# Uneven adjacency-packing schedule over an eight-slot row-word ring, with per-bank release of the attention accumulators and the word copy split between ScalarE and VectorE

A Trainium2 kernel in raw Bass, reviewed for correctness before it was run.

## The reference

~~~python
import numpy as np
import jax
import jax.numpy as jnp
def _softmax(x, axis=-1):
    return jax.nn.softmax(x, axis=axis)
def _gelu(x):
    return jax.nn.gelu(x, approximate=True)
def _silu(x):
    return jax.nn.silu(x)
def _sigmoid(x):
    return jax.nn.sigmoid(x)
def _layernorm(x, axis=-1, eps=1e-05):
    m = jnp.mean(x, axis=axis, keepdims=True)
    v = jnp.var(x, axis=axis, keepdims=True)
    return (x - m) / jnp.sqrt(v + eps)
def _scatter_add(tgt, idx, src, axis=0):
    return tgt.at[idx].add(src)
def _segment_sum(src, seg, n):
    return jax.ops.segment_sum(src, seg, n)
kernel_name = 'mk_adj_resnorm_d2_adj_r2_df4b3c'
def setup_inputs(seed: int=0):
    np.random.seed(seed)
    _w = jnp.asarray
    def _rec_inputs():
        import jax
        import jax.numpy as jnp
        _gk = jax.random.key(seed)
        x = -0.0002928 + 1 * jax.random.normal(jax.random.fold_in(_gk, 1), (4096, 256), jnp.float32)
        _a = jax.random.bernoulli(jax.random.fold_in(_gk, 2), 0.00195312, (4096, 4096))
        adj = _a.astype(jnp.int32)
        return (x, adj)
    x, adj = _rec_inputs()
    def _L0_gnn_setup():
        import jax, jax.numpy as jnp
        import numpy as np
        EPS = 1e-08
        key = jax.random.key(seed)
        k1, k2, k3 = jax.random.split(key, 3)
        N, IN_DIM, OUT_DIM = (4096, 256, 256)
        h = jax.random.normal(k1, (N, IN_DIM), dtype=jnp.float32)
        adj = jax.random.randint(k2, (N, N), 0, 2, dtype=jnp.int32)
        W = jax.random.normal(k3, (OUT_DIM, IN_DIM), dtype=jnp.float32) * (1.0 / np.sqrt(IN_DIM))
        return {'h': h, 'adj': adj, 'W': W}
    _L0_gnn_all = _L0_gnn_setup()
    _L0_gnn_in = {k: v for k, v in _L0_gnn_all.items() if k in ('W',)}
    del _L0_gnn_all
    def _L1_gnn_setup():
        import jax, jax.numpy as jnp
        import numpy as np
        N, D_IN, D_OUT = (4096, 256, 256)
        key = jax.random.key(seed)
        ks = jax.random.split(key, 8)
        scale_in = 1.0 / np.sqrt(D_IN)
        scale_cat = 1.0 / np.sqrt(2 * D_OUT)
        return {'x': jax.random.normal(ks[0], (N, D_IN), dtype=jnp.float32), 'adj': jax.random.randint(ks[1], (N, N), 0, 2, dtype=jnp.int32), 'W_self': jax.random.uniform(ks[2], (D_IN, D_OUT), jnp.float32, -scale_in, scale_in), 'b_self': jax.random.uniform(ks[3], (D_OUT,), jnp.float32, -scale_in, scale_in), 'W_nb': jax.random.uniform(ks[4], (D_IN, D_OUT), jnp.float32, -scale_in, scale_in), 'b_nb': jax.random.uniform(ks[5], (D_OUT,), jnp.float32, -scale_in, scale_in), 'W_comb': jax.random.uniform(ks[6], (2 * D_OUT, D_OUT), jnp.float32, -scale_cat, scale_cat), 'b_comb': jax.random.uniform(ks[7], (D_OUT,), jnp.float32, -scale_cat, scale_cat)}
    _L1_gnn_all = _L1_gnn_setup()
    _L1_gnn_in = {k: v for k, v in _L1_gnn_all.items() if k in ('W_self', 'b_self', 'W_nb', 'b_nb', 'W_comb', 'b_comb')}
    del _L1_gnn_all
    return {'x': x, 'adj': adj, 'L0_gnn_W': _L0_gnn_in['W'], 'L1_gnn_W_self': _L1_gnn_in['W_self'], 'L1_gnn_b_self': _L1_gnn_in['b_self'], 'L1_gnn_W_nb': _L1_gnn_in['W_nb'], 'L1_gnn_b_nb': _L1_gnn_in['b_nb'], 'L1_gnn_W_comb': _L1_gnn_in['W_comb'], 'L1_gnn_b_comb': _L1_gnn_in['b_comb']}
def reference(x, adj, L0_gnn_W, L1_gnn_W_self, L1_gnn_b_self, L1_gnn_W_nb, L1_gnn_b_nb, L1_gnn_W_comb, L1_gnn_b_comb):
    import jax
    import jax.numpy as jnp
    def _L0_gnn_ref(h, adj, W):
        import jax, jax.numpy as jnp
        import numpy as np
        EPS = 1e-08
        Wh = h @ W.T
        N = Wh.shape[0]
        norms = jnp.linalg.norm(Wh, axis=1, keepdims=True)
        sim = Wh @ Wh.T / (norms * norms.T + EPS)
        mask = (adj > 0) | jnp.eye(N, dtype=bool)
        sim_masked = jnp.where(mask, sim, -jnp.inf)
        alpha = jax.nn.softmax(sim_masked, axis=1)
        return alpha @ Wh
    def _L1_gnn_ref(x, adj, W_self, b_self, W_nb, b_nb, W_comb, b_comb):
        import jax, jax.numpy as jnp
        import numpy as np
        N, D_IN, D_OUT = (4096, 256, 256)
        mask = (adj > 0).astype(x.dtype)
        deg = jnp.sum(mask, axis=1, keepdims=True)
        agg = mask @ x / jnp.maximum(deg, 1.0)
        self_f = x @ W_self + b_self
        nb_f = agg @ W_nb + b_nb
        combined = jnp.concatenate([self_f, nb_f], axis=-1)
        out = combined @ W_comb + b_comb
        return jax.nn.relu(out)
    x = _layernorm(x + _L0_gnn_ref(x, adj, L0_gnn_W), axis=-1)
    x = _layernorm(x + _L1_gnn_ref(x, adj, L1_gnn_W_self, L1_gnn_b_self, L1_gnn_W_nb, L1_gnn_b_nb, L1_gnn_W_comb, L1_gnn_b_comb), axis=-1)
    return x
_drawn_inputs = setup_inputs
def setup_inputs(seed=0):
    import zlib
    import numpy as np
    out = dict(_drawn_inputs(seed))
    spreads = {}
    factors = {'L1_gnn_b_self': 6.224, 'L1_gnn_b_nb': 5.27, 'L1_gnn_b_comb': 3.169}
    for name, (base, spread) in spreads.items():
        noise = np.random.default_rng([zlib.crc32(name.encode()), seed]).standard_normal(out[name].shape)
        drawn = base * np.exp(spread * noise) if base else spread * noise
        out[name] = jnp.asarray(drawn.astype(out[name].dtype))
    for name, factor in factors.items():
        out[name] = (out[name] * factor).astype(out[name].dtype)
    return out
~~~

## The kernel before

This version passed the check below.

Parts that the change does not touch are left out, as marked.

~~~python
import concourse.bass as bass
from concourse import mybir
from contextlib import ExitStack
import math
N, D, P = 4096, 256, 128
KD = D // P
NT = N // P
SUB = 4
SW = SUB * P
NS = N // SW
BITS = 8
NC = NT // BITS
UNITS = BITS // 2
UPS = NC * UNITS
QUARTER = N // 4
VW = 2 * D + 2
LOW = D + 2
EPS_SIM = 1e-8
EPS_LN = 1e-5
SIM_SCALE = 1024.0
VAL_TOP = 8192.0
X1_SCALE = 2048.0
MASK_ONE = 2.0
EXP_BIAS = -1.0 + 13.0 * math.log(2.0)
def gnn_kernel(nc, x, adj, w0, w_self, b_self, w_nb, b_nb, w_comb, b_comb, out):
    f32, f16, bf16 = mybir.dt.float32, mybir.dt.float16, mybir.dt.bfloat16
    u16, u8, i32 = mybir.dt.uint16, mybir.dt.uint8, mybir.dt.int32
    ALU, ACT, AX = mybir.AluOpType, mybir.ActivationFunctionType, mybir.AxisListType
    ds = bass.ds
    ctx = ExitStack()
    with ctx:
        def sb(name, shape, dt):
            return ctx.enter_context(nc.sbuf_tensor(name, shape, dt))
        def sem(name):
            return ctx.enter_context(nc.semaphore(name))
        X = sb("X", [P, NT, D], f32)
        similar = sb("similar", [P, 2, KD, N], f16)
        values = sb("values", [P, NT, VW], f16)
        words = sb("words", [P, NS, NC, SW], u16)
        mask = sb("mask", [P, BITS, SW], u16)
        adj_in = sb("adj_in", [P, 2, QUARTER], i32)
        bits = sb("bits", [P, 2, QUARTER], bf16)
        pair = sb("pair", [P, 2, SW], bf16)
        exps_split = sb("exps_split", [P, 2, 2, SUB, 2, P], f16)
        mirror_in = sb("mirror_in", [P, 2, 2, 2, SW], f16)
        row_words = sb("row_words", [P, SUB, SW], bf16)
        Ph = sb("Ph", [P, UNITS, 2, SW], f16)
        Pl = sb("Pl", [P, UNITS, 2, SW], f16)
        M1 = sb("M1", [P, KD, D], f32)
        M2 = sb("M2", [P, KD, D], f32)
        bias = sb("bias", [P, D], f32)
        ident32 = sb("ident32", [P, P], f32)
        ident16 = sb("ident16", [P, P], f16)
        identb = sb("identb", [P, P], bf16)
        diag2 = sb("diag2", [P, P], f16)
        sign_junk = sb("sign_junk", [P, QUARTER], u8)
# ... lines 57 to 62 left out
        big = sb("big", [P, 4], f32)
        exp_bias = sb("exp_bias", [P, 1], f32)
        degree = sb("degree", [P, NT, 4], f32)
        rdeg = sb("rdeg", [P, NT], f32)
        rsum = sb("rsum", [P, SUB], f32)
        stats = sb("stats", [P, SUB, 6], f32)
        mean_sum, mean_gap, gap2, squares, mean = (
            sb(n, [P, SUB], f32) for n in ("mean_sum", "mean_gap", "gap2", "squares", "mean"))
        rstd = sb("rstd", [P, SUB], f32)
        stage = sb("stage", [P, SUB, D], f32)
        Wh = words[:, :, :, :].rearrange("p s c w -> p (s c w)").bitcast(f32).rearrange(
            "p (t d) -> p t d", d=D)
        wst = Ph[:, :, :, :].rearrange("p q k w -> p (q k w)").bitcast(f32).rearrange(
            "p (a d) -> p a d", d=D)
        w0_in, wself_in, wnb_in, wcomb_in = (
            wst[:, 0:2, :], wst[:, 2:4, :], wst[:, 4:6, :], mixed[:, :, :])
        wstT = Pl[:, :, :, :].rearrange("p q k w -> p (q k w)").bitcast(f32).rearrange(
            "p (a d) -> p a d", d=D)
        w0T, wselfT, wnbT = wstT[:, 0:2, :], wstT[:, 2:4, :], wstT[:, 4:6, :]
# ... lines 82 to 99 left out
        ps = ctx.enter_context(nc.psum_tensor("ps", [P, 8, 512], f32))
# ... lines 101 to 105 left out
        kept = nc.dram_tensor("kept_exps", (NS, NC, NS, NC, P, 2, P), f16, kind="Internal").ap()
# ... lines 107 to 117 left out
        ut_done, ut_copied = sem("unit_transposed"), sem("unit_copied")
        top_done, max_done, all_max, scale_done, vscale_done = (
            sem("row_max_done"), sem("max_done"), sem("all_max"), sem("scale_done"), sem("vscale_done"))
        vh_done, vl_done = sem("values_high"), sem("values_low")
        adj_ready = [sem("adj_ready0"), sem("adj_ready1")]
        bits_done, deg_done = sem("bits_done"), sem("deg_done")
        pairs_done, sums_done = sem("pairs_done"), sem("sums_done")
        kept_done = {b: sem(f"kept_done{b}") for b in range(1, NS)}
        mirror_ready = {b: sem(f"mirror_ready{b}") for b in range(NS - 1)}
        words_t, words_stored = sem("words_transposed"), sem("words_stored")
        unpacked, diag_done = sem("unpacked"), sem("diag_done")
        sims, exps, highs, lows, masked, attended = (
            sem("sims"), sem("exps"), sem("highs"), sem("lows"), sem("masked"), sem("attended"))
        rs_done, rs_scaled, attn_read = sem("rsum_done"), sem("rsum_scaled"), sem("attn_read")
        st_done, parts_done, var_done, rstd_done = (
            sem("stats_done"), sem("moment_parts"), sem("variance_done"), sem("rstd_done"))
        deg_sum, deg_max, rdeg_done = sem("deg_sum"), sem("deg_max"), sem("rdeg_done")
        x1_hi, x1_split = sem("x1_high"), sem("x1_split")
        mask_ready, mask_used = sem("mask_ready"), sem("mask_used")
# ... lines 137 to 141 left out
        block = ctx.enter_context(nc.Block())
        def since(eng, s, v):
            if not (isinstance(v, int) and v <= 0):
                eng.wait_ge(s, v)
        def pair_of(k):
            return UNITS - 1 - k % UNITS
# ... lines 148 to 153 left out
        def last_in_buffer(s, c, k):
            if k >= 2:
                return s, c, k - 2
            if isinstance(c, int) and c == 0:
                s, c = s - 1, NC
            if s < 0:
                return None
            return s, c - 1, max(i for i in (k, k + 2) if computed(s, i))
        def units_computed(s):
            return sum(1 for k in range(UNITS) if computed(s, k))
        def computed_before(s, c, k):
            return NC * sum(units_computed(i) for i in range(s)) + units_computed(s) * c + k
        VALUE_ORDER = [0] + list(range(NS - 1, 0, -1))
        def value_groups(k):
            return [(at, g) for at, g in enumerate(VALUE_ORDER)
                    if (g // 2 == pair_of(k) if g else k == 0)]
        def values_split(k):
            return sum(len(value_groups(i)) for i in range(k + 1))
        def computed_until(s, c, k):
            before = last_in_buffer(s, c, k)
            return computed_before(*before) + 1 if before else 0
        def unit_at(s, c, k):
            return UPS * s + UNITS * c + k
        def quarter(tile, r):
            return 4 * tile + r + 1
        @block.sync
        def _(sp):
            xv = x.rearrange("(t p) d -> p t d", p=P)
            def load_adj(tile, r):
                sp.dma_start(adj_in[:, r % 2, :],
                             adj[ds(tile * P, P), r * QUARTER:(r + 1) * QUARTER]).then_inc(adj_ready[r % 2], 16)
            def next_adj(tile, r):
                sp.wait_ge(bits_done, quarter(tile, r))
                load_adj(tile if r < 2 else tile + 1, (r + 2) % 4)
            def stage_x(g, odd):
                since(sp, xt_done, g - 1)
                sp.dma_start(x_stage[odd], xv[:, ds(g * SUB, SUB), :]).then_inc(staged[odd], 16)
            stage_x(0, 0)
            stage_x(1, 1)
# ... lines 193 to 201 left out
            def load_mirror(s, c, k):
                for kk in mirrored(s, k):
                    b = 2 * pair_of(k) + kk
                    since(sp, masked, unit_at(s, c, k) - 1)
                    sp.wait_ge(kept_done[s], 16 * NC * s)
                    sp.dma_start_transpose(
                        mirror_in[:, k % 2, kk, :, :],
                        kept[b, ds(c, 1), s, :, :, :, :].rearrange("o r p h n -> (o r p) (h n)")).then_inc(
                            mirror_ready[b], 16)
            def keep_exps(s, c, k):
                for kk in computed(s, k):
                    b = 2 * pair_of(k) + kk
                    if b > s:
                        sp.wait_ge(lows, computed_before(s, c, k) + 1)
                        sp.dma_start(kept[s, :, b, ds(c, 1), :, :, :].rearrange("t o p h n -> p t (o h n)"),
                                     exps_split[:, k % 2, kk, :, :, :].rearrange("p t h n -> p t (h n)")).then_inc(
                                         kept_done[b], 16)
            def traffic(s, c):
                end = isinstance(c, int) and c == NC - 1
                if s == 0:
                    some = NT // NC
                    sp.dma_start(X[:, ds(c * some, some), :], xv[:, ds(c * some, some), :]).then_inc(x_in, 16)
                for k in range(UNITS):
                    if k + 2 < UNITS:
                        load_mirror(s, c, k + 2)
                    elif not end:
                        load_mirror(s, c + 1, k - 2)
                    elif s + 1 < NS:
                        load_mirror(s + 1, 0, k - 2)
                    if s + 1 < NS and not (s + 2 == NS and end and k >= 2):
                        next_adj(SUB * (s + 1) + c, k)
                    keep_exps(s, c, k)
            for s in range(NS):
                with sp.Fori(0, NC - 1) as c:
                    traffic(s, c)
                traffic(s, NC - 1)
            def stage_x1(s):
                sp.dma_start(stage[:, :, :], X[:, ds(s * SUB, SUB), :]).then_inc(staged[0], 16)
            def store(s):
                sp.wait_ge(ln_done, NS + s + 1)
                sp.dma_start(out[ds(s * SW, SW), :].rearrange("(t p) d -> p t d", p=P),
                             result).then_inc(stored, 16)
            sp.wait_ge(ln_done, NS)
            stage_x1(0)
            with sp.Fori(1, NS) as s:
                sp.wait_ge(x1t_done, s)
                stage_x1(s)
                store(s - 1)
            store(NS - 1)
            sp.wait_ge(stored, 16 * NS)
        @block.gpsimd
        def _(pool):
# ... lines 254 to 277 left out
        def _(pe):
# ... lines 279 to 345 left out
            def similarities(s, c, k):
# ... lines 347 to 349 left out
                for kk in computed(s, k):
                    jb = NC * (2 * pair_of(k) + kk) + c
                    terms = [(hj, hi, d) for hj, hi in ((0, 0), (0, 1), (1, 0)) for d in range(KD)]
                    for i, (hj, hi, d) in enumerate(terms):
                        last = nc.tensor.matmul(sim_ps[k % 2][:, kk * SW:(kk + 1) * SW],
                                                similar[:, hj, d, ds(jb * P, P)],
                                                similar[:, hi, d, s * SW:(s + 1) * SW],
                                                start=(i == 0), stop=(i == len(terms) - 1))
                last.then_inc(sims, 1)
            def attend(s, c, k):
                n = unit_at(s, c, k)
                first = isinstance(c, int) and c == 0 and k == 0
                end = isinstance(c, int) and c == NC - 1 and k == UNITS - 1
                pe.wait_ge(masked, n + 1)
                if s == 0 and isinstance(c, int) and c == 0:
                    pe.wait_ge(vl_done, values_split(k))
                if first:
                    since(pe, attn_read, s)
                for kk in range(2):
                    jb = NC * (2 * pair_of(k) + kk) + c
                    row = values[:, ds(jb, 1), :].rearrange("p o w -> p (o w)")
                    for t in range(SUB):
                        hi = Ph[:, k, kk, t * P:(t + 1) * P]
                        lo = Pl[:, k, kk, t * P:(t + 1) * P]
                        nc.tensor.matmul(out_ps[:, t, 0:D + 1], hi, row[:, 0:D + 1],
                                         start=first and kk == 0, stop=False, skip_group_check=True)
                        nc.tensor.matmul(out_ps[:, t, 0:D], hi, row[:, LOW:LOW + D],
                                         start=False, stop=False, skip_group_check=True)
                        last = nc.tensor.matmul(out_ps[:, t, 0:D + 1], lo, row[:, 0:D + 1],
                                                start=False, stop=end and kk == 1, skip_group_check=True)
                last.then_inc(attended, 1)
            def transpose_words(s):
                pe.wait_ge(sums_done, 3 * SUB * (s + 1))
                since(pe, masked, UPS * s)
                for t in range(SUB):
                    for c in range(NC):
                        last = nc.tensor.transpose(word_ps[:, c * SW + t * P:c * SW + (t + 1) * P],
                                                   row_words[:, t, c * P:(c + 1) * P], identb[:])
                last.then_inc(words_t, 1)
            def attention_tile(s, begin):
                if begin:
                    pe.wait_ge(ut_copied, NS)
                else:
                    attend(s - 1, NC - 1, UNITS - 2)
                similarities(s, 0, 0)
                if begin:
                    pe.wait_ge(fused_copied, 2)
                transpose_words(s)
                if not begin:
                    attend(s - 1, NC - 1, UNITS - 1)
                pe.wait_ge(words_stored, 2 * s + 2)
                similarities(s, 0, 1)
                for q in range(2, UNITS):
                    similarities(s, 0, q)
                    attend(s, 0, q - 2)
                with pe.Fori(1, NC) as c:
                    for q in range(UNITS):
                        similarities(s, c, q)
                        attend(s, c - 1 if q < 2 else c, (q - 2) % UNITS)
            for s in range(NS):
                attention_tile(s, s == 0)
            for k in (UNITS - 2, UNITS - 1):
                attend(NS - 1, NC - 1, k)
            def aggregate(s, c, begin):
                first = isinstance(c, int) and c == 0
                end = isinstance(c, int) and c == NC - 1
                if begin:
                    pe.wait_ge(x1_split, 1 if first else c + 2)
                for b in range(BITS):
                    pe.wait_ge(mask_ready, BITS * (NC * s + c) + b + 1)
# ... lines 420 to 441 left out
            def features(s):
# ... lines 443 to 452 left out
                last.then_inc(feat_done, 1)
            def layer_tile(s, begin):
                if not begin:
                    pe.wait_ge(agg_copied, 2 * s)
# ... lines 457 to 468 left out
        def _(act):
            def rows(w):
                return w.rearrange("(k p) d -> p k d", p=P)
            act.dma_start(w0_in, rows(w0)).then_inc(w0_ready, 16)
            for dst, w in ((wself_in, w_self), (wnb_in, w_nb)):
                act.dma_start(dst, rows(w)).then_inc(w_in, 16)
            act.dma_start(wcomb_in, rows(w_comb)).then_inc(wc_in, 16)
            for i, b in enumerate((b_self, b_nb)):
                for k in range(KD):
                    act.dma_start(bcol[:, KD * i + k:KD * i + k + 1],
                                  b[k * P:(k + 1) * P].rearrange("(p o) -> p o", o=1)).then_inc(wc_in, 16)
            act.dma_start(bcomb_in, b_comb.rearrange("(o d) -> o d", o=1).broadcast_to([P, D])).then_inc(wc_in, 16)
            for i, wT in enumerate((wselfT, wnbT)):
                act.wait_ge(w_t, 2 + i)
                nc.scalar.copy(wT, ps[:, 6 + i, :].rearrange("p (k d) -> p k d", k=KD)).then_inc(w_tc, 1)
            def keep_wh(g, odd):
                act.wait_ge(wh_done, g + 1)
                wh = Wh[:, ds(g * SUB, SUB), :]
                nc.scalar.copy(wh, wh_ps[odd].rearrange("p (t d) -> p t d", d=D)).then_inc(wh_copied, 1)
                act.wait_ge(wh_copied, g + 1)
                for t in range(SUB):
                    last = nc.scalar.activation(sign_junk[:, t * D:(t + 1) * D],
# ... lines 491 to 493 left out
            def keep_unit(g):
                act.wait_ge(ut_done, g + 1)
                nc.scalar.copy(similar[:, :, :, ds(g * SW, SW)].rearrange("p h k n -> p (h k) n"),
                               ps_flat[:, 3072:4096].bitcast(f16).rearrange("p (a n) -> p a n", a=2 * KD)).then_inc(
                                   ut_copied, 1)
            def count_degree(tile, r, squared=None):
                act.wait_ge(bits_done, quarter(tile, r))
                act.wait_ge(sq_done, NS if squared is None else squared)
                since(act, deg_done, quarter(tile, r) - 1)
                nc.scalar.activation(sign_junk[:], bits[:, r % 2, :], ACT.Sign,
# ... lines 504 to 517 left out
            count_degree(SUB - 1, 2, NS)
            act.wait_ge(fused, 1)
            nc.scalar.copy(M1[:, :, :], ps[:, 2, :].rearrange("p (k d) -> p k d", k=KD))
            nc.scalar.copy(M2[:, :, :], ps[:, 3, :].rearrange("p (k d) -> p k d", k=KD)).then_inc(fused_copied, 1)
            keep_unit(NS - 1)
            def high_values(k):
                for _, g in value_groups(k):
                    nc.scalar.activation(values[:, g * SUB:(g + 1) * SUB, 0:D], Wh[:, g * SUB:(g + 1) * SUB, :],
                                         ACT.Copy, scale=big[:, 2:3]).then_inc(vh_done, 1)
            act.wait_ge(vscale_done, 1)
            high_values(0)
            def unit_exps(s, c, k):
# ... lines 530 to 533 left out
                z = sim_ps[k % 2][:, kks[0] * SW:2 * SW]
                act.wait_ge(sims, f + 1)
                nc.scalar.activation(z, z, ACT.Exp, bias=exp_bias[:], scale=1.0 / SIM_SCALE ** 2).then_inc(exps, 1)
                act.wait_ge(exps, f + 1)
                since(act, masked, unit_at(s, c, k) - 1)
                before = last_in_buffer(s, c, k)
                if before:
                    s0, c0, k0 = before
                    for b in kept_blocks(s0, k0):
                        act.wait_ge(kept_done[b], 16 * (NC * s0 + c0 + 1))
                nc.scalar.copy(exps_split[:, k % 2, kks[0]:2, :, 0, :].rearrange("p k t n -> p (k t) n"),
                               z.rearrange("p (t n) -> p t n", n=P)).then_inc(highs, 1)
            def iteration(s, c, begin):
                for k in range(UNITS):
                    if begin and k == 0:
                        act.wait_ge(words_t, s + 1)
                        act.wait_ge(vl_done, NS if s else 1)
                        nc.scalar.copy(words[:, s, 0, :], word_ps[:, 0:SW]).then_inc(words_stored, 1)
                    unit_exps(s, c, k)
                    if begin and k == 0:
                        nc.scalar.copy(words[:, s, 1:NC, :].rearrange("p c w -> p (c w)"),
                                       word_ps[:, SW:NC * SW]).then_inc(words_stored, 1)
                    if begin and s == 0 and k + 1 < UNITS:
                        high_values(k + 1)
                    tile = SUB * (s + 1) + c
                    if s + 1 < NS or (begin and k == 0):
                        count_degree(tile if k else tile - 1, (k - 1) % 4)
            for s in range(NS):
                iteration(s, 0, True)
                with act.Fori(1, NC) as c:
                    iteration(s, c, False)
            def high_x1(c, b0, b1):
                nc.scalar.mul(x1c[:, c, b0:b1, 0:D], Xc[:, c, b0:b1, :], X1_SCALE).then_inc(x1_hi, 1)
            act.wait_ge(attended, UPS * NS)
            act.wait_ge(ln_done, NS - 1)
            high_x1(0, 0, BITS - 1)
            act.wait_ge(ln_done, NS)
            high_x1(0, BITS - 1, BITS)
            for c in range(1, NC):
                high_x1(c, 0, BITS)
            with act.Fori(0, NS) as s:
                act.wait_ge(mask_used, BITS * NC * (s + 1))
                since(act, feat_done, s)
                nc.scalar.mul(aggT[:, 0, :], ps[:, 0, :], 1.0 / (MASK_ONE * X1_SCALE)).then_inc(agg_copied, 1)
                act.wait_ge(x1t_done, s + 1)
                nc.scalar.copy(x1T, ps_flat[:, 1024:2048].rearrange("p (t k n) -> p t k n", t=SUB, k=KD)).then_inc(
                    x1t_copied, 1)
        @block.vector
        def _(dve):
# ... lines 583 to 590 left out
            def guard_norms(g):
                dve.wait_ge(sq_done, g + 1)
                since(dve, unit_done, g)
                nc.vector.tensor_scalar(rnorm[:], norm2[:, ds(g * SUB, SUB)], EPS_SIM, 1.0 / SIM_SCALE ** 2,
                                        ALU.add, ALU.mult).then_inc(n2_done, 1)
            def split_units(g):
                dve.wait_ge(rn_done, g + 1)
# ... lines 598 to 607 left out
                last.then_inc(unit_done, 1)
            def pack(tile, r):
                m = quarter(tile, r)
                dve.wait_ge(adj_ready[r % 2], 16 * (2 * tile + r // 2) + 16)
                since(dve, deg_done, m - 2)
                since(dve, pairs_done, m - 2)
                for i in range(2):
                    last = nc.vector.tensor_scalar(bits[:, r % 2, i * SW:(i + 1) * SW],
                                                   adj_in[:, r % 2, i * SW:(i + 1) * SW],
                                                   0, float(2 ** (2 * r + i)), ALU.is_gt, ALU.mult)
                last.then_inc(bits_done, 1)
                dve.wait_ge(bits_done, m)
                since(dve, sums_done, 3 * tile + r - 1)
                nc.vector.tensor_tensor(out=pair[:, r % 2, :], in0=bits[:, r % 2, 0:SW],
                                        in1=bits[:, r % 2, SW:2 * SW], op=ALU.add).then_inc(pairs_done, 1)
                dve.wait_ge(pairs_done, m)
            def add_pair(s, t, r):
                tile = SUB * s + t
                if r == 0:
                    return
                if r == 1:
                    since(dve, words_t, s)
                row = row_words[:, ds(t, 1), :].rearrange("p o w -> p (o w)")
                if r > 1:
                    dve.wait_ge(sums_done, 3 * tile + r - 1)
                nc.vector.tensor_tensor(out=row, in0=pair[:, 0, :] if r == 1 else row, in1=pair[:, r % 2, :],
                                        op=ALU.add).then_inc(sums_done, 1)
            def quarter_words(tile, r):
                pack(tile, r)
                add_pair(0, tile, r)
            copy_xt(0, 0)
            copy_xt(1, 1)
            for r in range(2):
                quarter_words(0, r)
            guard_norms(0)
            with dve.Fori(0, NS // 2 - 1) as i:
                for odd in range(2):
                    g = 2 * i + 1 + odd
                    copy_xt(g + 1, odd)
# ... lines 647 to 660 left out
            dve.wait_ge(top_done, 1)
            nc.vector.tensor_scalar(big[:, 0:1], big[:, 0:1], EPS_SIM, None, ALU.add).then_inc(max_done, 1)
            split_units(NS - 1)
            quarter_words(SUB - 1, 3)
            dve.wait_ge(fused, 1)
            nc.vector.tensor_tensor(out=bias[:], in0=ps[:, 4, 0:D], in1=bcomb_in, op=ALU.add).then_inc(
                fused_copied, 1)
            dve.wait_ge(scale_done, 1)
            nc.vector.tensor_scalar(big[:, 2:3], big[:, 2:3], VAL_TOP, None, ALU.mult)
            nc.vector.tensor_scalar(big[:, 3:4], big[:, 3:4], 1.0 / VAL_TOP, None, ALU.mult).then_inc(vscale_done, 1)
            dve.wait_ge(vscale_done, 1)
            def low_values(k):
                for at, g in value_groups(k):
                    dve.wait_ge(vh_done, at + 1)
                    nc.vector.scalar_tensor_tensor(values[:, g * SUB:(g + 1) * SUB, LOW:LOW + D],
                                                   Wh[:, g * SUB:(g + 1) * SUB, :], big[:, 2:3],
                                                   values[:, g * SUB:(g + 1) * SUB, 0:D],
                                                   ALU.mult, ALU.subtract).then_inc(vl_done, 1)
            low_values(0)
            def unpack(s, c, k):
# ... lines 681 to 700 left out
            def unit_mask(s, c, k):
# ... lines 702 to 713 left out
                if kks:
# ... lines 715 to 717 left out
                    split = exps_split[:, k % 2, kks[0]:2, :, :, :].rearrange("p k t h n -> p (k t) h n")
                    for h, dst in enumerate((Ph, Pl)):
                        last = nc.vector.tensor_tensor(
                            out=dst[:, k, kks[0]:2, :].rearrange("p k (t n) -> p (k t) n", n=P),
                            in0=split[:, :, h, :], in1=m, op=ALU.mult)
                last.then_inc(masked, 1)
            def read_attention(s):
                dve.wait_ge(attended, UPS * (s + 1))
                dve.wait_ge(x_in, 16 * NC)
                since(dve, attn_read, s)
                since(dve, ln_done, s)
                nc.vector.reciprocal(rsum[:], out_ps[:, :, D]).then_inc(rs_done, 1)
                dve.wait_ge(rs_done, s + 1)
                nc.vector.tensor_scalar(rsum[:], rsum[:], big[:, 3:4], None, ALU.mult).then_inc(rs_scaled, 1)
                dve.wait_ge(rs_scaled, s + 1)
                for t in range(SUB):
                    row = X[:, ds(SUB * s + t, 1), :].rearrange("p o d -> p (o d)")
                    last = nc.vector.scalar_tensor_tensor(mixed[:, t, :], out_ps[:, t, 0:D], rsum[:, t:t + 1], row,
                                                          ALU.mult, ALU.add)
                last.then_inc(attn_read, 1)
            def moments_of(tiles, at):
                since(dve, ln_done, at)
                for t in range(SUB):
                    last = nc.vector.bn_stats(stats[:, t, :], tiles(t))
                last.then_inc(st_done, 1)
                dve.wait_ge(st_done, at + 1)
                even, odd = stats[:, :, 0:3], stats[:, :, 3:6]
                nc.vector.tensor_tensor(out=mean_sum[:], in0=even[:, :, 1], in1=odd[:, :, 1], op=ALU.add)
                nc.vector.tensor_tensor(out=mean_gap[:], in0=even[:, :, 1], in1=odd[:, :, 1], op=ALU.subtract)
                nc.vector.tensor_tensor(out=squares[:], in0=even[:, :, 2], in1=odd[:, :, 2],
                                        op=ALU.add).then_inc(parts_done, 1)
                dve.wait_ge(parts_done, 2 * at + 1)
                nc.vector.tensor_scalar(mean[:], mean_sum[:], 0.5, None, ALU.mult)
                nc.vector.tensor_tensor(out=gap2[:], in0=mean_gap[:], in1=mean_gap[:], op=ALU.mult)
                nc.vector.tensor_scalar(squares[:], squares[:], 1.0 / D, EPS_LN, ALU.mult, ALU.add).then_inc(
                    parts_done, 1)
                dve.wait_ge(parts_done, 2 * at + 2)
                nc.vector.scalar_tensor_tensor(rstd[:], gap2[:], 0.25, squares[:], ALU.mult, ALU.add).then_inc(
                    var_done, 1)
            def normalise(dst, tiles, at):
                dve.wait_ge(rstd_done, at + 1)
                for t in range(SUB):
                    last = nc.vector.tensor_scalar(dst(t), tiles(t), mean[:, t:t + 1], rstd[:, t:t + 1],
                                                   ALU.subtract, ALU.mult)
                last.then_inc(ln_done, 1)
            def x_tile(s):
                return lambda t: X[:, ds(SUB * s + t, 1), :].rearrange("p o d -> p (o d)")
            def mixed_tile(t):
                return mixed[:, t, :]
            def iteration(s, c, finish):
                for k in range(UNITS):
                    if finish and k == 0:
                        dve.wait_ge(words_stored, 2 * s + 1)
                    elif finish and k == 1:
                        dve.wait_ge(words_stored, 2 * s + 2)
                    unpack(s, c, k)
                    unit_low(s, c, k)
                    unit_mask(s, c, k)
                    if finish and s > 0 and k == 0:
                        read_attention(s - 1)
                    if s + 1 < NS:
                        pack(SUB * (s + 1) + c, k)
                        add_pair(s + 1, c, k)
                    if finish and s > 0 and k == 1:
                        dve.wait_ge(attn_read, s)
                        moments_of(mixed_tile, s - 1)
                    if finish and s > 0 and k == 3:
                        normalise(x_tile(s - 1), mixed_tile, s - 1)
                    if finish and s == 0 and k + 1 < UNITS:
                        low_values(k + 1)
            for s in range(NS):
                iteration(s, 0, True)
                with dve.Fori(1, NC) as c:
                    iteration(s, c, False)
            def unpack_late(s, c, begin):
                w = words[:, ds(s, 1), ds(c, 1), :].rearrange("p o a w -> p (o a w)")
                for b in range(BITS):
                    if not begin:
                        dve.wait_ge(mask_used, BITS * (NC * s + c - 1) + b + 1)
                    nc.vector.tensor_scalar(mask[:, b, :], w, 14 - b, 0x4000,
                                            ALU.logical_shift_left, ALU.bitwise_and).then_inc(mask_ready, 1)
            dve.wait_ge(deg_done, 4 * NT)
            nc.vector.tensor_reduce(out=rdeg[:], in_=degree[:], op=ALU.add, axis=AX.X).then_inc(deg_sum, 1)
            dve.wait_ge(deg_sum, 1)
            nc.vector.tensor_scalar(rdeg[:], rdeg[:], 1.0, None, ALU.max).then_inc(deg_max, 1)
            dve.wait_ge(deg_max, 1)
            nc.vector.reciprocal(rdeg[:], rdeg[:]).then_inc(rdeg_done, 1)
            dve.wait_ge(masked, UPS * NS)
            unpack_late(0, 0, True)
            def low_x1(c, b0, b1, at):
                dve.wait_ge(x1_hi, at)
                nc.vector.scalar_tensor_tensor(x1c[:, c, b0:b1, LOW:LOW + D], Xc[:, c, b0:b1, :], X1_SCALE,
                                               x1c[:, c, b0:b1, 0:D], ALU.mult, ALU.subtract).then_inc(x1_split, 1)
            read_attention(NS - 1)
            low_x1(0, 0, BITS - 1, 1)
            dve.wait_ge(attn_read, NS)
            moments_of(mixed_tile, NS - 1)
            normalise(x_tile(NS - 1), mixed_tile, NS - 1)
            dve.wait_ge(ln_done, NS)
            low_x1(0, BITS - 1, BITS, 2)
            for c in range(1, NC):
                low_x1(c, 0, BITS, 2 + c)
            def keep_aggregate(s):
                dve.wait_ge(mask_used, BITS * NC * (s + 1))
                since(dve, feat_done, s)
                nc.vector.tensor_scalar(aggT[:, 1, :], ps[:, 1, :], 1.0 / (MASK_ONE * X1_SCALE), None,
                                        ALU.mult).then_inc(agg_copied, 1)
            def sum_features(s):
                dve.wait_ge(feat_done, s + 1)
                since(dve, ln_done, NS + s)
                nc.vector.tensor_tensor(out=feat, in0=ps[:, 4:8, 0:D],
                                        in1=bias[:].rearrange("p (o d) -> p o d", o=1).broadcast_to([P, SUB, D]),
                                        op=ALU.add).then_inc(feat_b, 1)
                dve.wait_ge(feat_b, s + 1)
                for t in range(SUB):
# ... lines 833 to 837 left out
                nc.vector.scalar_tensor_tensor(feat, feat, 0.0, X[:, ds(SUB * s, SUB), :],
                                               ALU.max, ALU.add).then_inc(feat_res, 1)
            def finish_features(s):
                dve.wait_ge(feat_res, s + 1)
                moments_of(lambda t: feat[:, t, :], NS + s)
                since(dve, stored, 16 * s)
                normalise(lambda t: result[:, t, :], lambda t: feat[:, t, :], NS + s)
            def layer_tile(s, begin):
                if not begin:
                    unpack_late(s, 0, False)
# ... lines 848 to 860 left out
_INS = ['x', 'adj', 'L0_gnn_W', 'L1_gnn_W_self', 'L1_gnn_b_self', 'L1_gnn_W_nb', 'L1_gnn_b_nb',
        'L1_gnn_W_comb', 'L1_gnn_b_comb']
def kernel(**inputs):
# ... lines 864 to 869 left out
    for name in _INS:
        a = _np.ascontiguousarray(inputs[name])
        arrays[f"in_{name}_dram"] = a
        args.append(nc.dram_tensor(f"in_{name}_dram", a.shape, _mybir.dt.from_np(a.dtype), kind="ExternalInput").ap())
    args.append(nc.dram_tensor("out_0_dram", (N, D), _mybir.dt.float32, kind="ExternalOutput").ap())
# ... lines 875 to 878 left out
~~~

## The change

The change spreads the adjacency packing unevenly over the attention loop, following the table `PACKED`, so that early steps with spare time pack ahead and late steps pack little or nothing. `row_words` grows to a ring of eight tiles to hold the tiles packed ahead, and `stage` now lives in its upper half. VectorE takes over most of the copy of the transposed words. `attn_read` now counts single tiles, so that TensorE can restart each accumulator bank as soon as that bank has been read.

~~~diff
--- before.py
+++ after.py
@@ -14,8 +14,10 @@
 UPS = NC * UNITS
 QUARTER = N // 4
 VW = 2 * D + 2
 LOW = D + 2
+RING = 2 * SUB
+PACKED = ((1, 1, 1, 2), (1, 2, 2, 2), (1, 1, 1, 1), (1, 1, 1, 1), (0, 1, 1, 1), (0, 1, 1, 1), (0, 1, 1, 0), (0, 0, 0, 0))
 EPS_SIM = 1e-8
 EPS_LN = 1e-5
 SIM_SCALE = 1024.0
 VAL_TOP = 8192.0
@@ -42,9 +44,9 @@
         bits = sb("bits", [P, 2, QUARTER], bf16)
         pair = sb("pair", [P, 2, SW], bf16)
         exps_split = sb("exps_split", [P, 2, 2, SUB, 2, P], f16)
         mirror_in = sb("mirror_in", [P, 2, 2, 2, SW], f16)
-        row_words = sb("row_words", [P, SUB, SW], bf16)
+        row_words = sb("row_words", [P, RING, SW], bf16)
         Ph = sb("Ph", [P, UNITS, 2, SW], f16)
         Pl = sb("Pl", [P, UNITS, 2, SW], f16)
         M1 = sb("M1", [P, KD, D], f32)
         M2 = sb("M2", [P, KD, D], f32)
@@ -68,9 +70,10 @@
         stats = sb("stats", [P, SUB, 6], f32)
         mean_sum, mean_gap, gap2, squares, mean = (
             sb(n, [P, SUB], f32) for n in ("mean_sum", "mean_gap", "gap2", "squares", "mean"))
         rstd = sb("rstd", [P, SUB], f32)
-        stage = sb("stage", [P, SUB, D], f32)
+        stage = row_words[:, SUB:RING, :].rearrange("p t w -> p (t w)").bitcast(f32).rearrange(
+            "p (t d) -> p t d", d=D)
         Wh = words[:, :, :, :].rearrange("p s c w -> p (s c w)").bitcast(f32).rearrange(
             "p (t d) -> p t d", d=D)
         wst = Ph[:, :, :, :].rearrange("p q k w -> p (q k w)").bitcast(f32).rearrange(
             "p (a d) -> p a d", d=D)
@@ -123,9 +126,9 @@
         bits_done, deg_done = sem("bits_done"), sem("deg_done")
         pairs_done, sums_done = sem("pairs_done"), sem("sums_done")
         kept_done = {b: sem(f"kept_done{b}") for b in range(1, NS)}
         mirror_ready = {b: sem(f"mirror_ready{b}") for b in range(NS - 1)}
-        words_t, words_stored = sem("words_transposed"), sem("words_stored")
+        words_t, words_first, words_rest = sem("words_transposed"), sem("words_first"), sem("words_rest")
         unpacked, diag_done = sem("unpacked"), sem("diag_done")
         sims, exps, highs, lows, masked, attended = (
             sem("sims"), sem("exps"), sem("highs"), sem("lows"), sem("masked"), sem("attended"))
         rs_done, rs_scaled, attn_read = sem("rsum_done"), sem("rsum_scaled"), sem("attn_read")
@@ -162,8 +165,25 @@
         def units_computed(s):
             return sum(1 for k in range(UNITS) if computed(s, k))
         def computed_before(s, c, k):
             return NC * sum(units_computed(i) for i in range(s)) + units_computed(s) * c + k
+        def tiles_packed(s, c, c0):
+            n = PACKED[s][c0]
+            first = SUB + sum(sum(PACKED[i]) for i in range(s)) + sum(PACKED[s][:c0])
+            return [first + n * (c - c0) + i for i in range(n)]
+        def quarters_packed(s, c, c0, k):
+            tiles = tiles_packed(s, c, c0)
+            return [(tiles[j // 4], j % 4) for j in range(len(tiles) * k, len(tiles) * (k + 1))]
+        def spans(s):
+            ends = [c for c in range(2, NC) if PACKED[s][c] != PACKED[s][c - 1]] + [NC]
+            return list(zip([1] + ends[:-1], ends))
+        def over_c(eng, s, body):
+            for c0, c1 in spans(s):
+                if c1 - c0 == 1:
+                    body(c0, c0)
+                else:
+                    with eng.Fori(c0, c1) as c:
+                        body(c, c0)
         VALUE_ORDER = [0] + list(range(NS - 1, 0, -1))
         def value_groups(k):
             return [(at, g) for at, g in enumerate(VALUE_ORDER)
                     if (g // 2 == pair_of(k) if g else k == 0)]
@@ -215,9 +235,9 @@
                         sp.wait_ge(lows, computed_before(s, c, k) + 1)
                         sp.dma_start(kept[s, :, b, ds(c, 1), :, :, :].rearrange("t o p h n -> p t (o h n)"),
                                      exps_split[:, k % 2, kk, :, :, :].rearrange("p t h n -> p t (h n)")).then_inc(
                                          kept_done[b], 16)
-            def traffic(s, c):
+            def traffic(s, c, c0):
                 end = isinstance(c, int) and c == NC - 1
                 if s == 0:
                     some = NT // NC
                     sp.dma_start(X[:, ds(c * some, some), :], xv[:, ds(c * some, some), :]).then_inc(x_in, 16)
@@ -227,15 +247,24 @@
                     elif not end:
                         load_mirror(s, c + 1, k - 2)
                     elif s + 1 < NS:
                         load_mirror(s + 1, 0, k - 2)
-                    if s + 1 < NS and not (s + 2 == NS and end and k >= 2):
-                        next_adj(SUB * (s + 1) + c, k)
+                    for tile, q in quarters_packed(s, c, c0, k):
+                        if not (isinstance(tile, int) and tile == NT - 1 and q >= 2):
+                            next_adj(tile, q)
                     keep_exps(s, c, k)
             for s in range(NS):
-                with sp.Fori(0, NC - 1) as c:
-                    traffic(s, c)
-                traffic(s, NC - 1)
+                traffic(s, 0, 0)
+                for c0, c1 in spans(s):
+                    if c1 == NC or s == NS - 2:
+                        c1 -= 1
+                    if c1 - c0 == 1:
+                        traffic(s, c0, c0)
+                    elif c1 > c0:
+                        with sp.Fori(c0, c1) as c:
+                            traffic(s, c, c0)
+                    if c1 + 1 == NC or s == NS - 2:
+                        traffic(s, c1, c0)
             def stage_x1(s):
                 sp.dma_start(stage[:, :, :], X[:, ds(s * SUB, SUB), :]).then_inc(staged[0], 16)
             def store(s):
                 sp.wait_ge(ln_done, NS + s + 1)
@@ -362,14 +391,14 @@
                 end = isinstance(c, int) and c == NC - 1 and k == UNITS - 1
                 pe.wait_ge(masked, n + 1)
                 if s == 0 and isinstance(c, int) and c == 0:
                     pe.wait_ge(vl_done, values_split(k))
-                if first:
-                    since(pe, attn_read, s)
                 for kk in range(2):
                     jb = NC * (2 * pair_of(k) + kk) + c
                     row = values[:, ds(jb, 1), :].rearrange("p o w -> p (o w)")
                     for t in range(SUB):
+                        if first and kk == 0 and s > 0:
+                            pe.wait_ge(attn_read, SUB * (s - 1) + t + 1)
                         hi = Ph[:, k, kk, t * P:(t + 1) * P]
                         lo = Pl[:, k, kk, t * P:(t + 1) * P]
                         nc.tensor.matmul(out_ps[:, t, 0:D + 1], hi, row[:, 0:D + 1],
                                          start=first and kk == 0, stop=False, skip_group_check=True)
@@ -383,9 +412,9 @@
                 since(pe, masked, UPS * s)
                 for t in range(SUB):
                     for c in range(NC):
                         last = nc.tensor.transpose(word_ps[:, c * SW + t * P:c * SW + (t + 1) * P],
-                                                   row_words[:, t, c * P:(c + 1) * P], identb[:])
+                                                   row_words[:, SUB * (s % 2) + t, c * P:(c + 1) * P], identb[:])
                 last.then_inc(words_t, 1)
             def attention_tile(s, begin):
                 if begin:
                     pe.wait_ge(ut_copied, NS)
@@ -396,9 +425,10 @@
                     pe.wait_ge(fused_copied, 2)
                 transpose_words(s)
                 if not begin:
                     attend(s - 1, NC - 1, UNITS - 1)
-                pe.wait_ge(words_stored, 2 * s + 2)
+                pe.wait_ge(words_first, s + 1)
+                pe.wait_ge(words_rest, s + 1)
                 similarities(s, 0, 1)
                 for q in range(2, UNITS):
                     similarities(s, 0, q)
                     attend(s, 0, q - 2)
@@ -542,27 +572,23 @@
                     for b in kept_blocks(s0, k0):
                         act.wait_ge(kept_done[b], 16 * (NC * s0 + c0 + 1))
                 nc.scalar.copy(exps_split[:, k % 2, kks[0]:2, :, 0, :].rearrange("p k t n -> p (k t) n"),
                                z.rearrange("p (t n) -> p t n", n=P)).then_inc(highs, 1)
-            def iteration(s, c, begin):
+            def iteration(s, c, c0, begin):
                 for k in range(UNITS):
                     if begin and k == 0:
                         act.wait_ge(words_t, s + 1)
                         act.wait_ge(vl_done, NS if s else 1)
-                        nc.scalar.copy(words[:, s, 0, :], word_ps[:, 0:SW]).then_inc(words_stored, 1)
+                        nc.scalar.copy(words[:, s, 0, :], word_ps[:, 0:SW]).then_inc(words_first, 1)
                     unit_exps(s, c, k)
-                    if begin and k == 0:
-                        nc.scalar.copy(words[:, s, 1:NC, :].rearrange("p c w -> p (c w)"),
-                                       word_ps[:, SW:NC * SW]).then_inc(words_stored, 1)
                     if begin and s == 0 and k + 1 < UNITS:
                         high_values(k + 1)
-                    tile = SUB * (s + 1) + c
-                    if s + 1 < NS or (begin and k == 0):
-                        count_degree(tile if k else tile - 1, (k - 1) % 4)
+                    for tile, q in quarters_packed(s, c, c0, k):
+                        count_degree(tile if q else tile - 1, (q - 1) % 4)
             for s in range(NS):
-                iteration(s, 0, True)
-                with act.Fori(1, NC) as c:
-                    iteration(s, c, False)
+                iteration(s, 0, 0, True)
+                over_c(act, s, lambda c, c0: iteration(s, c, c0, False))
+            count_degree(NT - 1, 3)
             def high_x1(c, b0, b1):
                 nc.scalar.mul(x1c[:, c, b0:b1, 0:D], Xc[:, c, b0:b1, :], X1_SCALE).then_inc(x1_hi, 1)
             act.wait_ge(attended, UPS * NS)
             act.wait_ge(ln_done, NS - 1)
@@ -620,22 +646,19 @@
                 since(dve, sums_done, 3 * tile + r - 1)
                 nc.vector.tensor_tensor(out=pair[:, r % 2, :], in0=bits[:, r % 2, 0:SW],
                                         in1=bits[:, r % 2, SW:2 * SW], op=ALU.add).then_inc(pairs_done, 1)
                 dve.wait_ge(pairs_done, m)
-            def add_pair(s, t, r):
-                tile = SUB * s + t
+            def add_pair(tile, slot, r):
                 if r == 0:
                     return
-                if r == 1:
-                    since(dve, words_t, s)
-                row = row_words[:, ds(t, 1), :].rearrange("p o w -> p (o w)")
+                row = row_words[:, ds(slot, 1), :].rearrange("p o w -> p (o w)")
                 if r > 1:
                     dve.wait_ge(sums_done, 3 * tile + r - 1)
                 nc.vector.tensor_tensor(out=row, in0=pair[:, 0, :] if r == 1 else row, in1=pair[:, r % 2, :],
                                         op=ALU.add).then_inc(sums_done, 1)
             def quarter_words(tile, r):
                 pack(tile, r)
-                add_pair(0, tile, r)
+                add_pair(tile, tile, r)
             copy_xt(0, 0)
             copy_xt(1, 1)
             for r in range(2):
                 quarter_words(0, r)
@@ -723,19 +746,18 @@
                 last.then_inc(masked, 1)
             def read_attention(s):
                 dve.wait_ge(attended, UPS * (s + 1))
                 dve.wait_ge(x_in, 16 * NC)
-                since(dve, attn_read, s)
+                since(dve, attn_read, SUB * s)
                 since(dve, ln_done, s)
                 nc.vector.reciprocal(rsum[:], out_ps[:, :, D]).then_inc(rs_done, 1)
                 dve.wait_ge(rs_done, s + 1)
                 nc.vector.tensor_scalar(rsum[:], rsum[:], big[:, 3:4], None, ALU.mult).then_inc(rs_scaled, 1)
                 dve.wait_ge(rs_scaled, s + 1)
                 for t in range(SUB):
                     row = X[:, ds(SUB * s + t, 1), :].rearrange("p o d -> p (o d)")
-                    last = nc.vector.scalar_tensor_tensor(mixed[:, t, :], out_ps[:, t, 0:D], rsum[:, t:t + 1], row,
-                                                          ALU.mult, ALU.add)
-                last.then_inc(attn_read, 1)
+                    nc.vector.scalar_tensor_tensor(mixed[:, t, :], out_ps[:, t, 0:D], rsum[:, t:t + 1], row,
+                                                   ALU.mult, ALU.add).then_inc(attn_read, 1)
             def moments_of(tiles, at):
                 since(dve, ln_done, at)
                 for t in range(SUB):
                     last = nc.vector.bn_stats(stats[:, t, :], tiles(t))
@@ -763,33 +785,36 @@
             def x_tile(s):
                 return lambda t: X[:, ds(SUB * s + t, 1), :].rearrange("p o d -> p (o d)")
             def mixed_tile(t):
                 return mixed[:, t, :]
-            def iteration(s, c, finish):
+            def iteration(s, c, c0, finish):
                 for k in range(UNITS):
                     if finish and k == 0:
-                        dve.wait_ge(words_stored, 2 * s + 1)
-                    elif finish and k == 1:
-                        dve.wait_ge(words_stored, 2 * s + 2)
+                        dve.wait_ge(words_first, s + 1)
                     unpack(s, c, k)
+                    if finish and k == 0:
+                        nc.vector.tensor_copy(words[:, s, 1:NC, :].rearrange("p c w -> p (c w)"),
+                                              word_ps[:, SW:NC * SW]).then_inc(words_rest, 1)
                     unit_low(s, c, k)
                     unit_mask(s, c, k)
                     if finish and s > 0 and k == 0:
                         read_attention(s - 1)
-                    if s + 1 < NS:
-                        pack(SUB * (s + 1) + c, k)
-                        add_pair(s + 1, c, k)
+                    for tile, q in quarters_packed(s, c, c0, k):
+                        pack(tile, q)
+                        add_pair(tile, tile - slot_base(s, c0, tile), q)
                     if finish and s > 0 and k == 1:
-                        dve.wait_ge(attn_read, s)
+                        dve.wait_ge(attn_read, SUB * s)
                         moments_of(mixed_tile, s - 1)
                     if finish and s > 0 and k == 3:
                         normalise(x_tile(s - 1), mixed_tile, s - 1)
                     if finish and s == 0 and k + 1 < UNITS:
                         low_values(k + 1)
+            def slot_base(s, c0, tile):
+                t = tile if isinstance(tile, int) else tiles_packed(s, c0, c0)[0]
+                return t - t % RING
             for s in range(NS):
-                iteration(s, 0, True)
-                with dve.Fori(1, NC) as c:
-                    iteration(s, c, False)
+                iteration(s, 0, 0, True)
+                over_c(dve, s, lambda c, c0: iteration(s, c, c0, False))
             def unpack_late(s, c, begin):
                 w = words[:, ds(s, 1), ds(c, 1), :].rearrange("p o a w -> p (o a w)")
                 for b in range(BITS):
                     if not begin:
@@ -809,9 +834,9 @@
                 nc.vector.scalar_tensor_tensor(x1c[:, c, b0:b1, LOW:LOW + D], Xc[:, c, b0:b1, :], X1_SCALE,
                                                x1c[:, c, b0:b1, 0:D], ALU.mult, ALU.subtract).then_inc(x1_split, 1)
             read_attention(NS - 1)
             low_x1(0, 0, BITS - 1, 1)
-            dve.wait_ge(attn_read, NS)
+            dve.wait_ge(attn_read, SUB * NS)
             moments_of(mixed_tile, NS - 1)
             normalise(x_tile(NS - 1), mixed_tile, NS - 1)
             dve.wait_ge(ln_done, NS)
             low_x1(0, BITS - 1, BITS, 2)
~~~

## The check

The check is the build for the chip, then a run in the instruction-level simulator with its race detector on. The run must end, and the outputs must be finite and agree with the reference within bounds. The ways it can end:

A. it passes
B. a data race: two accesses to the same memory (SBUF, PSUM or DRAM) that nothing orders, a PSUM bank conflict among them
C. a semaphore race: a wait that different increments can meet, or an increment or clear that is not ordered with a wait and can change what the wait sees
D. deadlock or hang: instructions wait on each other for ever, whether the build finds the cycle, the simulator stops, or the run times out
E. NaN or inf turns up in an output or on the way
F. wrong values: finite, but they differ from the reference by more than the check allows
G. a read of memory that was never written or still holds another tile's data, or an access out of bounds
H. the build refuses the kernel: no space, an operand or instruction that the hardware rules do not allow, or a check of the builder such as low-precision accumulation
I. the chip stops the program with an error

## The review, before the run

**Schedule.** The rows of `PACKED` sum to 5, 7, 4, 4, 3, 3, 2 and 0, which is 28. With the four prologue tiles that makes 32. The last tile packed in each step is 8, 15, 19, 23, 26, 29, 31. `transpose_words(s + 1)` needs 7, 11, 15, 19, 23, 27, 31, so supply is always in time.

**Ring.** Tile T reuses the slot of tile T-8.
- Tile 8 (s=0) needs transpose 0, tiles 12 to 15 (s=1) need transpose 1, and tiles 16 to 19 need transpose 2. Later tiles follow the same pattern.
- VectorE has passed `dve.wait_ge(words_first, s + 1)` by then, and ScalarE raises that only after `words_t`. The dropped `words_t` wait is therefore covered.
- `slot_base` keeps every looped span inside 0..7; the widest is tiles 10 to 15, slots 2 to 7.

**`stage` alias.** Both views are 4096 bytes. `stage_x1(0)` waits for `ln_done` NS, which follows the last transpose through `attended`. This is safe.

**Words copy.** VectorE reads `word_ps` after `words_first`. TensorE waits for both `words_first` and `words_rest` before `similarities(s, 0, 1)`. The values are integers up to 255, exact in bf16. This is safe.

**`attn_read`.** It is raised four times per step. TensorE waits for `SUB * (s - 1) + t + 1` before bank t, and the final wait is 32. The counts agree.

**Degrees.** ScalarE lags packing by one quarter. With two quarters per unit, the second pack waits for `deg_done` m-2, which ScalarE reaches after that unit's exponentials. The last quarter is counted after the loops. There is no cycle here.

**Sync traffic loop: least trust.** `spans(0)` is [(1, 3), (3, 4)], because row 0 is (1, 1, 1, 2).
- Span (1, 3): `if c1 == NC or s == NS - 2` does not fire, so c1 stays 3. `Fori(1, 3)` runs c = 1 and 2. Then `if c1 + 1 == NC` is 3 + 1 == 4, which is true, so `traffic(0, 3, 1)` is emitted.
- Span (3, 4): c1 drops to 3 and the loop is empty. The same test is true again, so `traffic(0, 3, 3)` is emitted.

Column 3 of step 0 is therefore issued twice. Spans (1, 4) emit it once, and s=6 is unrolled correctly, so only s=0 is hit.

Consequences, numbering quarters as j = 4*tile + r:
- `X[:, 24:32]` is loaded twice. Nothing waits on `x_in` until `read_attention(0)` in step 1, so no wait on `x_in` orders the two DMA writes. The Trainium skill, "DMA: Bandwidth & Descriptors", says sharing a queue or engine does not order two DMAs. `x_in` reaches 80, while VectorE waits for 64.
- The first call loads j = 30 to 33. The second loads 30 to 37, since its early `bits_done` waits are already met. Repeats of 30 and 32 and the real 34 all go to `adj_in[:, 0]` with nothing between them.
- `pack(8, 2)` (j = 34) waits for `adj_ready[0]` 288. The repeated j = 30 load supplies that value, so VectorE reads the wrong quarter while the repeat of 32 and the load of 34 are writing.
- `keep_exps(0, 3, 0)` runs again when `exps_split[:, 0]` already holds unit 2. It stores unit 2's data under unit 0's blocks. Its extra `kept_done[6]` and `kept_done[7]` increments are not what ScalarE checks before reusing the buffer.

**Hang?** Every repeat adds increments, so waits are met early rather than never. In the first call each load that VectorE needs is issued before SP waits on a later `lows`. No cycle appears.

**Which report comes first.** The repeated X load is the first instruction of the second call, so an unordered write pair is the earliest event. If the detector treated DMAs of one queue as ordered, `adj_in` would come next. There the same repeats also make the `adj_ready` wait ambiguous, which could be reported as a semaphore race.

Chances: A 4%, B 69%, C 17%, D 3%, E 1%, F 3%, G 1%, H 2%, I 0%.

Forecast: B

## The result

The version failed with a data race.

~~~text
RaceCondition: Single-core race (core 0)
WRITE(adj_in) without proper synchronization with prior op WRITE(adj_in) that updates adj_ready0 to 288, but this WRITE only waited on adj_ready0 >= 272. Both are SDMA packets (numbered per (queue, engine) ring, over the whole run, in the order their producers registered them): prior is packets on HWDGE queue of SP (qSPDynamicHW) engines 0,1,2,3,4,5,6,7,8,9,10,11,12,13,14,15 (#75 on engine 0); current is packets on HWDGE queue of SP (qSPDynamicHW) engines 0,1,2,3,4,5,6,7,8,9,10,11,12,13,14,15 (#79 on engine 0): same ring (engine 0), but no packet from #75 up to (not including) #79 carries DMB  [cut]
Prior Instruction I-303 :  SP DMACopy wait:S[bits_done]>=29 out=[dt.int32@adj_in_set:[[2048, 128], [1, 1024]]] in=[dt.int32@in_adj_dram_set+3672064:[[4096, 128], [1, 1024]]] queue=qSPDynamicHW mode=Copy oob_is_err=True cce_op=AluOpType.bypass single_packet=False ant_dge_precooked=True  update:S[adj_ready0]+=16
Current Instruction I-311 :  SP DMACopy wait:S[bits_done]>=31 out=[dt.int32@adj_in_set:[[2048, 128], [1, 1024]]] in=[dt.int32@in_adj_dram_set+4194304:[[4096, 128], [1, 1024]]] queue=qSPDynamicHW mode=Copy oob_is_err=True cce_op=AluOpType.bypass single_packet=False ant_dge_precooked=True  update:S[adj_ready0]+=16
~~~

## The repair

A later version passed the same check. Against the failing version:

~~~diff
--- before.py
+++ after.py
@@ -249,27 +249,26 @@
                     elif s + 1 < NS:
                         load_mirror(s + 1, 0, k - 2)
                     for tile, q in quarters_packed(s, c, c0, k):
                         if not (isinstance(tile, int) and tile == NT - 1 and q >= 2):
                             next_adj(tile, q)
                     keep_exps(s, c, k)
             for s in range(NS):
                 traffic(s, 0, 0)
                 for c0, c1 in spans(s):
-                    if c1 == NC or s == NS - 2:
-                        c1 -= 1
-                    if c1 - c0 == 1:
+                    apart = c1 == NC or s == NS - 2
+                    if c1 - apart - c0 == 1:
                         traffic(s, c0, c0)
-                    elif c1 > c0:
-                        with sp.Fori(c0, c1) as c:
+                    elif c1 - apart > c0:
+                        with sp.Fori(c0, c1 - apart) as c:
                             traffic(s, c, c0)
-                    if c1 + 1 == NC or s == NS - 2:
-                        traffic(s, c1, c0)
+                    if apart:
+                        traffic(s, c1 - 1, c0)
             def stage_x1(s):
                 sp.dma_start(stage[:, :, :], X[:, ds(s * SUB, SUB), :]).then_inc(staged[0], 16)
             def store(s):
                 sp.wait_ge(ln_done, NS + s + 1)
                 sp.dma_start(out[ds(s * SW, SW), :].rearrange("(t p) d -> p t d", p=P),
                              result).then_inc(stored, 16)
             sp.wait_ge(ln_done, NS)
             stage_x1(0)
             with sp.Fori(1, NS) as s:
~~~

## Why

**The fault.** In the sync traffic loop, `if c1 == NC or s == NS - 2: c1 -= 1` rewrites `c1`. The later test `if c1 + 1 == NC or s == NS - 2` then tries to recover from `c1` whether the last column was peeled off. It cannot tell a `c1` lowered from 4 to 3 from one that was 3 all along.

`NC` is 4 and `PACKED[0]` is (1, 1, 1, 2), so `spans(0)` is [(1, 3), (3, 4)].
- Span (1, 3) is not lowered. `Fori(1, 3)` covers columns 1 and 2, then 3 + 1 == 4 emits `traffic(0, 3, 1)`.
- Span (3, 4) is lowered to an empty loop and emits `traffic(0, 3, 3)`.

Column 3 of step 0 is issued twice. The other rows give a single span (1, 4), except s=6, which `s == NS - 2` unrolls correctly.

**From there to the message.** Number quarters j = 4*tile + r. `next_adj` for quarter j loads j + 2, and even j go to `adj_in[:, 0]`.
- The first call covers tile 7, by the entry `PACKED[0][1]`, and loads 30, 31, 32, 33. Load 30 is the sixteenth even load and brings `adj_ready0` to 256. Load 32 brings it to 272.
- The second call covers tiles 7 and 8 and loads 30 to 37. Its repeat of 30 brings the semaphore to 288, its repeat of 32 to 304.

The prior instruction reads at 3672064 = 896 * 4096 + 2048, which is tile 7, r = 2, so j = 30. It waits `bits_done` 29, and its update to 288 marks it as the repeat. The current one reads at 4194304 = 1024 * 4096, which is j = 32, and waits `bits_done` 31. Being after the repeat of 30, it is the repeat of 32.

Both `bits_done` values were reached during the first pass over column 3, so neither wait orders the two writes. The 272 fits `pack(8, 0)`, whose wait is 16 * 16 + 16. SP would have learned of it through the `lows` wait in the first call's last `keep_exps`; the body of `unit_low` is left out, so this link is inferred. Packets #75 to #79 also fit, at one number per DMA on engine 0: loads 30 and 31, two `keep_exps` stores for blocks 6 and 7, then load 32.

**The repair.** `apart = c1 == NC or s == NS - 2` is taken from the untouched `c1`, and `if apart:` replaces the second test. For step 0, span (1, 3) now gives `Fori(1, 3)` and nothing more, and span (3, 4) gives only `traffic(0, 3, 3)`. The `c1 - apart` bounds and `traffic(s, c1 - 1, c0)` emit what the other steps already had.

This is a cure. No wait was added; the extra loads are gone. Load 32 is issued once, after `pack(7, 2)`, which waited for the 256 that the one load 30 sets. The repeated X load and `keep_exps` stores vanish too.

The row-word ring, the `stage` alias, the `attn_read` counts, the split word copy and `over_c` are untouched in the passing version. They have no part in the fault.

**Not settled.** The repeated load of `X[:, 24:32]` comes earlier in the second call, yet it is not the pair reported. The message says that no packet from #75 up to #79 carries DMB and is cut there, so it says nothing of the X pair. A possible reason, not confirmed: load 32, whose 272 SP had learned of, was issued after the first X load on the same engines, and the Trainium skill, "DMA: Bandwidth & Descriptors", states that an engine's semaphore increment lands after that engine's earlier writes.

## On a chip

It would very likely do harm. The Trainium skill, "DMA: Bandwidth & Descriptors", states that two DMAs on the same engine and queue are not ordered and that the ordering an author has is the wait for the full completion count. By the code, the repeat of quarter 30 raises `adj_ready0` to the 288 that `pack(8, 2)` waits for, so VectorE could pack the wrong adjacency quarter (not run).

## The review in hindsight

The review named the cause and the letter. The deciding step was evaluating `spans(0)` with the real table row and running both spans through both tests, down to "3 + 1 == 4, which is true, so `traffic(0, 3, 1)` is emitted". Its list of loads, 30 to 33 and then 30 to 37, contains the reported pair: "Repeats of 30 and 32 and the real 34 all go to `adj_in[:, 0]` with nothing between them."

One real flaw concerns which pair is reported. It wrote "The repeated X load is the first instruction of the second call, so an unordered write pair is the earliest event", and put `adj_in` next only "If the detector treated DMAs of one queue as ordered". The tool reported `adj_in` while saying that the same ring was not enough. The statement that nothing waits on `x_in` before `read_attention(0)` also rested only on the lines printed. The letter did not depend on this.

## What to carry to other kernels

When a loop is split into spans with a peeled last trip, enumerate the trips each engine emits from the real table and check that every trip appears exactly once. Do not decide whether a trip was peeled by testing a bound that has already been changed; keep the decision in its own flag, as the repair does. A repeated DMA adds increments and writes its buffer again, so it need not hang: it can let waits pass early and leave two writes to one buffer unordered, even on one queue.
